# A change to a kernel

A Trainium2 kernel in raw Bass. Each change is traced through the code before it is run; then its result is given, and at the end why.

## The inputs

From the reference program:

~~~python
kernel_name = 'mk_gnn_preln_d4_gnn_r8_034a32'
~~~

The reference program's inputs, by name, type and shape:

~~~text
x: float32 [6250, 128]
src: int32 [100000]
dst: int32 [100000]
edge_attr_64: float32 [100000, 64]
edge_weight: float32 [100000]
edge_weight1: float32 [100000, 1]
L0_gnn_Wf1: float32 [1, 64]
L0_gnn_bf1: float32 [64]
L0_gnn_Wf2: float32 [64, 64]
L0_gnn_bf2: float32 [64]
L0_gnn_Wi1: float32 [128, 128]
L0_gnn_bi1: float32 [128]
L0_gnn_Wi2: float32 [128, 128]
L0_gnn_bi2: float32 [128]
L0_gnn_gamma: float32 [128]
L0_gnn_beta: float32 [128]
L0_gnn_mov_mean: float32 [128]
L0_gnn_mov_var: float32 [128]
L1_gnn_W: float32 [2, 128, 128]
L1_gnn_att_src: float32 [2, 128]
L1_gnn_att_dst: float32 [2, 128]
L1_gnn_bias: float32 [2, 128]
L1_gnn_gamma: float32 [2, 128]
L1_gnn_beta: float32 [2, 128]
L2_gnn_global_state: float32 [64]
L2_gnn_Wm1: float32 [128, 256]
L2_gnn_bm1: float32 [128]
L2_gnn_Wm2: float32 [128, 128]
L2_gnn_bm2: float32 [128]
L2_gnn_Wu1: float32 [128, 320]
L2_gnn_bu1: float32 [128]
L2_gnn_Wu2: float32 [128, 128]
L2_gnn_bu2: float32 [128]
L2_gnn_ln_g: float32 [128]
L2_gnn_ln_b: float32 [128]
L3_gnn_W: float32 [128, 128]
L3_gnn_att_src: float32 [8, 16]
L3_gnn_att_dst: float32 [8, 16]
L3_gnn_bias: float32 [128]
~~~

## The kernel

This version passes the check below. Parts that the changes do not touch are left out, as marked.

~~~python
from contextlib import ExitStack, contextmanager
import concourse.bass as bass
from concourse import mybir
F32 = mybir.dt.float32
I32 = mybir.dt.int32
BF16 = mybir.dt.bfloat16
ALU = mybir.AluOpType
ACT = mybir.ActivationFunctionType
AX = mybir.AxisListType
P = 128
N = 6250
E = 100000
D = 128
EA = 64
NF = 64
NODE_TILES = -(-N // P)
# ... lines 17 to 20 left out
FULL = N // P
REST = N - FULL * P
EP, EC = 128, 784
WHOLE = E // EP
SPILL = E - EP * WHOLE
G = 8
MAX_TILES = (E + NODE_TILES * (P - 1)) // P
NT = -(-MAX_TILES // (2 * G)) * 2 * G
ITERS = NT // (2 * G)
SLOTS = NT * P
# ... lines 31 to 36 stand in the diff
CH = EC // CHUNKS
CR = CH // (2 * SC)
RW = 72
R_DLOC, R_SRC, R_POS, R_W, R_SLOC = 64, 65, 66, 67, 68
AW = D + 8
# ... lines 42 to 48 left out
class Steps:
    def __init__(self, eng, sem, start=0):
        self.eng, self.sem, self.start, self.n = eng, sem, start, 0
    def then(self, ins):
        ins.then_inc(self.sem, 1)
        self.n += 1
        self.eng.wait_ge(self.sem, self.start + self.n)
def later(i):
    return not (isinstance(i, int) and i == 0)
def looped(eng, n, body):
    body(0, True)
    with eng.Fori(1, n) as i:
        body(i, False)
def gnn(nc, a, out):
    ctx = ExitStack()
    names = [0]
    def sem(name):
        names[0] += 1
        return nc.alloc_semaphore(name=f"{name}_{names[0]}")
    @contextmanager
    def stage_of_work():
        before = nc.snapshot_sems()
# ... lines 71 to 73 left out
    def dram(name, shape, dt=F32):
        return nc.dram_tensor(name, shape, dt, kind="Internal").ap()
    def sbuf(stack, name, shape, dt=F32):
        names[0] += 1
        return stack.enter_context(nc.sbuf_tensor(f"{name}_{names[0]}", shape, dt))
    rec_d = dram("edge_records", [SLOTS, RW])
# ... lines 80 to 85 stand in the diff
            return sbuf(ctx, name, shape, dt)
        bank = [ctx.enter_context(nc.psum_tensor(f"bank{i}", [P, 512], F32)) for i in range(8)]
        iota_row = sb("iota_row", [P, P])
# ... lines 89 to 91 left out
        src_ix = sb("src_ix", [P, NT + DEEP * G], I32)
        tile_of_d = sb("tile_of_d", [1, NTP], I32)
        acc_of_d = sb("acc_of_d", [1, NTP], I32)
        acc_of_s = sb("acc_of_s", [1, NTP], I32)
# ... lines 96 to 101 left out
        rows = [edge_buf[:, h * G * AW:(h + 1) * G * AW].rearrange("p (j w) -> p j w", j=G) for h in range(2)]
# ... lines 103 to 155 left out
        def setup():
# ... lines 157 to 175 left out
            row = [carve(acc_arena, [EP, EC], I32) for q in range(2)]
# ... lines 177 to 213 left out
            with stage_of_work():
                attr_in, meta_in, scattered = ([sem(f"{n}{h}") for h in range(2)] for n in ("attr_in", "meta_in", "scattered"))
                tick, cleared, root_asked, root_done, chunk_ready, chunk_steps, x_in, msgs_padded = (
                    sem(n) for n in ("tick", "cleared", "root_asked", "root_done", "chunk_ready", "chunk_steps", "x_in",
                                     "msgs_padded"))
                attr_v = a["edge_attr_64"][0:EP * WHOLE].rearrange("(p c) w -> p c w", c=WHOLE)
                spill_set = sem("spill_set")
# ... lines 221 to 224 left out
                nodes_in = sem("nodes_in")
                consts, pads, edges_in, weights_in, filled, steps_v, steps_p = (
                    sem("consts"), sem("pads"), sem("edges_in"), sem("weights_in"), sem("filled"),
                    sem("steps_v"), sem("steps_p"))
                loop_a, loop_b, loop_c, counts_ready, offs_in_psum = (
                    sem(n) for n in ("loop_a", "loop_b", "loop_c", "counts_ready", "offs_in_psum"))
                src_keys, sign_sums = sem("src_keys"), sem("sign_sums")
                filt_ready, cos_ready, upto_ready, upto_turned, reached_ready, tiles_counted = (
                    sem(n) for n in ("filt_ready", "cos_ready", "upto_ready", "upto_turned", "reached_ready", "tiles_counted"))
                tanh_ready, tanh_used = ([sem(f"{n}{h}") for h in range(2)] for n in ("tanh_ready", "tanh_used"))
                masked_s, slots_s, heads_in, att_ready, filter_taken = (
                    sem(n) for n in ("masked_s", "slots_s", "heads_in", "att_ready", "filter_taken"))
                wT_ready, wT_copied, cvec_ready, steps_a = sem("wT_ready"), sem("wT_copied"), sem("cvec_ready"), sem("steps_a")
                x_zero, bnv, bns = sem("x_zero"), sem("bnv"), sem("bns")
                NW = len(vec) + len(mat) + 7 + 9 + len(bias_row)
                with nc.Block() as block:
                    @block.sync
                    def _(sp):
# ... lines 243 to 271 left out
                        sp.dma_start(X[0:REST, FULL, :], a["x"][FULL * P:N, :]).then_inc(x_in, 16)
                        sp.wait_ge(pads, 1)
                        sp.dma_start(rec_d.rearrange("(k p j) w -> p k (j w)", p=P, j=G),
                                     pad_rec[:, :].unsqueeze(1).to_broadcast([P, NT // G, G * RW])).then_inc(filled, 16)
# ... lines 276 to 282 left out
                        def body(i, first):
                            if not isinstance(i, int):
                                pad_messages(i * part - part, part)
                            for h in range(2):
# ... lines 287 to 293 left out
                                else:
                                    sp.dma_start(rec[h][:, :, 0:EA],
                                                 attr_v[:, bass.ds((2 * i + h) * SC, SC), :]).then_inc(attr_in[h], 16)
# ... lines 297 to 341 left out
                        def body(i, first):
                            for h in range(2):
                                pool.wait_ge(loop_b, i * 12 + 8)
                                nc.gpsimd.tensor_tensor(cums[h][:, 1, :], cums[h][:, 1, :], eqs[h][:, 1, :], ALU.mult).then_inc(masked_s, 1)
                                pool.wait_ge(masked_s, i * 2 + h + 1)
                                if not (first and h == 0):
                                    pool.wait_ge(slots_s, i * 2 + h)
                                nc.gpsimd.tensor_tensor(pos[1][:, 0:CH], pos[1][:, 0:CH], cums[h][:, 1, :], ALU.add) \
                                    .then_inc(slots_s, 1)
# ... lines 351 to 372 left out
                        def body(i, first, last=False):
                            for h in range(2):
                                pe.wait_ge(tanh_ready[h], i * 2 + 2)
                                for q in range(2):
                                    ins = nc.tensor.matmul(bank[6 + q][0:EP, 0:EC // 2], diag[h][0:EP, 0:EP],
                                                           th[h][:, q * (EC // 2):(q + 1) * (EC // 2)],
                                                           start=first and h == 0, stop=last and h == 1)
                                ins.then_inc(tanh_used[h], 1)
# ... lines 381 to 416 left out
                    def _(act):
                        st = Steps(act, steps_a)
                        act.wait_ge(src_keys, 1)
                        def sign_round(i, first):
                            for h in range(2):
# ... lines 422 to 424 left out
                                nc.scalar.activation(equal[2 * h + 1], key[1], ACT.Sign, scale=-1.0,
                                                     bias=sign_at[:, bass.ds(b, 1)],
                                                     accum_out=signs[:, bass.ds(b + 1, 1)]).then_inc(sign_sums, 1)
                        looped(act, NB2 // 2, sign_round)
                        act.wait_ge(filt_ready, 1)
                        def body(i, first):
                            for h in range(2):
                                if not first:
                                    act.wait_ge(tanh_used[h], i)
                                f = i * 2 + h
                                nc.scalar.activation(diag[h], ident[:, :], ACT.Copy, scale=wf2_sum[:, bass.ds(f, 1)]) \
                                    .then_inc(tanh_ready[h], 1)
                                nc.scalar.activation(th[h], wt, ACT.Tanh, bias=fbias[0:EP, bass.ds(f, 1)],
                                                     scale=fscale[0:EP, bass.ds(f, 1)]).then_inc(tanh_ready[h], 1)
# ... lines 439 to 452 left out
                        def rounds(lo, hi):
                            def body(i, first):
                                for h in range(2):
                                    if first:
                                        act.wait_ge(cleared, 2)
                                    else:
                                        act.wait_ge(scattered[h], i * (16 * SC))
                                    nc.scalar.copy(rec[h][:, :, EA:EA + 5], meta[:, bass.ds((2 * i + h) * SC, SC), :]) \
                                        .then_inc(meta_in[h], 1)
                                    nc.scalar.copy(ixs[h], row[0][:, bass.ds((2 * i + h) * SC, SC)]).then_inc(meta_in[h], 1)
# ... lines 463 to 481 left out
                    def _(dve):
# ... lines 483 to 501 left out
                        def count_round(i, first):
                            for h in range(2):
# ... lines 504 to 506 left out
                                v.tensor_scalar(equal[2 * h], key[0], iota_row[0:EP, bass.ds(b, 1)], 0.0,
                                                ALU.is_equal, ALU.add, accum_out=count[0][:, bass.ds(b, 1)]).then_inc(loop_a, 1)
# ... lines 509 to 647 left out
        class Dense:
            def __init__(self, work, roots=0, on_pool=None):
                steps, pool_steps, pool_done, asked, done = (
                    sem(n) for n in ("dense_steps", "pool_steps", "pool_done", "asked", "done"))
# ... lines 652 to 685 left out
        def node_product(srcs, ws, after, before=None, normed=None, cols=D, w2=None, bias=None, store=None,
                         behind=None):
            k = len(srcs)
            norm_done, ready, turned, turned_sb, in_hid, hid_ready, prod, taken, steps, stored = (
                sem(n) for n in ("norm_done", "ready", "turned", "turned_sb", "in_hid", "hid_ready", "prod", "taken", "steps", "stored"))
            turns = 2 if k == 1 else 1
            dve_copies = normed is not None and before is None
            with nc.Block() as block:
# ... lines 694 to 717 left out
                if store:
                    @block.sync
                    def _(sp):
                        table, rows_out, words = store
# ... lines 722 to 733 left out
                def _(pe):
# ... lines 735 to 746 left out
                    def first(g):
# ... lines 748 to 804 left out
        def softplus_product(src, w1, bias, w2, before, after):
            flat = [t[:, :, :].rearrange("p b f -> p (b f)") for t in (XI, Y)]
            words = GN * P
            ready, turned, turned_sb, in_hid, z_out, absolute, exps, logs, halves, prod, taken, steps = (
                sem(n) for n in ("ready", "turned", "turned_sb", "in_hid", "z_out", "absolute", "exps", "logs", "halves",
                                 "prod", "taken", "steps"))
            half_groups = (0, NG // 2, NG)
            half = [slice(half_groups[n] * words, half_groups[n + 1] * words) for n in range(2)]
            with nc.Block() as block:
# ... lines 814 to 864 left out
                def _(act):
# ... lines 866 to 879 left out
                    for n in range(2):
                        nc.scalar.activation(flat[1][:, half[n]], flat[1][:, half[n]], ACT.Exp, bias=zero1[:, :], scale=-1.0) \
                            .then_inc(exps, 1)
                    for n in range(2):
                        act.wait_ge(exps, n + 1)
                        nc.scalar.activation(flat[1][:, half[n]], flat[1][:, half[n]], ACT.Ln, bias=one1[:, :]).then_inc(logs, 1)
        one1 = sb("one1", [P, 1])
        HALVES = ROUNDS * DEEP
        Yflat = Y[:, :, :].rearrange("p b f -> p (b f)")
# ... lines 889 to 894 stand in the diff
        adc = sb("adc", [P, NBP * 48], BF16)
        turned_buf = sb("turned_buf", [P, DEEP * G * P // 2])
        words = G * P // 2
        ohbT = [turned_buf[:, q * words:(q + 1) * words].bitcast(BF16) for q in range(DEEP)]
        attrT = [turned_buf[0:EA, h * G * P:(h + 1) * G * P] for h in range(2)]
        pk = sb("pk", [P, G, 16])
        poolt, spt = sem("pool_tick"), sem("sync_tick")
        Hflat = H[:, :, :].rearrange("p b w -> p (b w)")
        def tiles_of_half(t):
            return t.rearrange("p (j n) -> p j n", j=G)
        def onehot(h, loc):
            return nc.vector.tensor_tensor(tiles_of_half(oh[h]), bank[4][:, 0:P].unsqueeze(1).to_broadcast([P, G, P]),
                                           loc.to_broadcast([P, G, P]), ALU.is_equal)
        sums = [ACC[:, :, :].rearrange("p b w -> p (b w)"), Hflat]
        def node_tiles(engine, tiles, n, halves=1):
            return nc.values_load_multi_w_load_instructions(
                tiles[0:1, bass.ds(n * G, halves * G)], engines=[engine], min_val=0,
                max_val=(NODE_TILES - 1) * (AW if tiles is not tile_of_d else 1),
                skip_runtime_bounds_check_because="setup cuts them at NODE_TILES - 1")[1]
        def known(n, least):
            return not isinstance(n, int) or n >= least
        class Places:
            def __init__(self, sets, per_bank):
                self.sets, self.per_bank, self.banks = sets, per_bank, -(-G // per_bank)
# ... lines 919 to 922 left out
        def sum_tiles(pe, n, q, places, onehots, messages, w, added):
            if known(n, places.sets):
# ... lines 925 to 931 left out
        def add_to(dve, n, q, places, accs, at, w, summed, signals, added):
            dve.wait_ge(summed, signals)
# ... lines 934 to 940 left out
        def layer0_dst_pass():
            rec_in, scaled, sent, kept, oh_out, turned_out = (
                [sem(f"{n}{h}") for h in range(2)] for n in ("rec_in", "scaled", "sent", "kept", "oh_out", "turned_out"))
            oh_ready, pe_done, ohT_ready, narrowed, psum_free = (
                sem(n) for n in ("oh_ready", "pe_done", "ohT_ready", "narrowed", "psum_free"))
            cleared = sem("cleared")
            fields = XI[:, :, :].rearrange("p b f -> p (b f)")[:, 0:NT * 5].rearrange("p (t k) -> p t k", k=5)
            rec_v = rec_d.rearrange("(k p j) w -> k p (j w)", p=P, j=G)
            with nc.Block() as block:
                @block.sync
                def _(sp):
                    def keep_onehots(i, h):
                        sp.wait_ge(oh_ready, 2 * i + h + 1)
                        sp.sem_inc(spt, 1)
# ... lines 955 to 957 left out
                        sp.sem_inc(spt, 1)
                        sp.dma_start(turned_d[bass.ds(2 * i + h, 1)].rearrange("k p w -> (k p) w"), ohbT[h]) \
                            .then_inc(turned_out[h], 16)
                    def body(i, first):
                        for h in range(2):
                            if not first:
                                sp.wait_ge(kept[h], i)
                                sp.sem_inc(spt, 1)
                            sp.dma_start(recs[h][:, :, :].rearrange("p j w -> p (j w)"),
                                         rec_v[bass.ds(2 * i + h, 1)].rearrange("k p w -> (k p) w")).then_inc(rec_in[h], 16)
                            if h:
                                keep_onehots(i, 0)
                            elif not first:
                                keep_onehots(i - 1, 1)
# ... lines 972 to 977 left out
                def _(dve):
                    def prepare(i, h):
                        t = i * 2 * G + h * G
                        dve.wait_ge(rec_in[h], i * 16 + 16)
                        nc.vector.tensor_copy(fields[:, bass.ds(t, G), :], recs[h][:, :, EA:EA + 5]).then_inc(kept[h], 1)
                        dve.wait_ge(kept[h], i + 1)
                        if later(i):
                            dve.wait_ge(pe_done, i * 2 + h - 1)
                            dve.wait_ge(oh_out[h], i * 16)
                        onehot(h, fields[:, bass.ds(t, G), 0:1]).then_inc(oh_ready, 1)
                    def finish(i, h):
# ... lines 989 to 996 left out
                        dve.wait_ge(pe_done, i * 2 + h + 2)
# ... lines 998 to 1004 left out
                    for h in range(2):
                        nc.vector.memset(rows[h][:, :, D:D + 8], 0.0).then_inc(cleared, 1)
# ... lines 1007 to 1011 left out
                    def body(i, last):
                        for h in range(2):
                            nh, step = ahead(h)
                            if not (last and h == 1):
                                prepare(i + step, nh)
                            finish(i, h)
# ... lines 1018 to 1026 left out
                def _(pe):
# ... lines 1028 to 1035 left out
                    def pick(i, h):
# ... lines 1037 to 1045 left out
                        ins.then_inc(pe_done, 1)
                    turn(0, 0).then_inc(pe_done, 1)
                    def body(i, last):
                        for h in range(2):
                            nh, step = ahead(h)
                            if not (last and h == 1):
                                turn(i + step, nh)
                            pick(i, h)
# ... lines 1054 to 1058 left out
                def _(act):
                    nc.scalar.copy(ACC[:, :, :], zero1[:, :].unsqueeze(2).to_broadcast([P, NBP, AW]))
                    def copy_turned(i, h):
                        if later(i):
                            act.wait_ge(turned_out[h], i * 16)
                        act.wait_ge(pe_done, i * 2 + h + 1)
                        for n in range(2):
                            at = slice(n * 512, n * 512 + 512)
                            nc.scalar.copy(ohT[h][:, at], bank[n][:, :]).then_inc(ohT_ready, 1)
                            nc.scalar.copy(ohbT[h][:, at], bank[n][:, :]).then_inc(narrowed, 1)
                    looped(act, ITERS, lambda i, first: [copy_turned(i, h) for h in range(2)])
                @block.gpsimd
                def _(pool):
                    with pool.Fori(0, ITERS) as i:
                        for h in range(2):
                            pool.wait_ge(scaled[h], i * 4 + 4)
                            pool.sem_inc(poolt, 1)
                            for j in range(G):
                                pool.indirect_dma_start(
                                    msg_d, bass.IndirectOffsetOnAxis(ap=ixr[h][:, j:j + 1], axis=0),
                                    rows[h][:, j, 0:MW], None, bounds_check=SLOTS - 1, oob_is_err=False).then_inc(sent[h], 16)
                    for h in range(2):
                        pool.wait_ge(sent[h], 16 * G * ITERS)
        gmax, gmax_all = sb("gmax", [P, 8]), sb("gmax_all", [P, 8])
        def layer0_src_pass():
# ... lines 1084 to 1090 stand in the diff
            sent_msgs = [t[:, q * G * MW:(q + 1) * G * MW] for t in places for q in range(t.shape[1] // (G * MW))][0:deep]
            by_tile = [m.rearrange("p (j w) -> p j w", w=MW) for m in sent_msgs]
            onehots = [oh[q % oh_deep] for q in range(deep)]
            rounds = HALVES // deep
            by_vector = deep - 1
            with nc.Block() as block:
                @block.sync
                def _(sp):
                    def body(i, first):
                        for q in range(deep):
                            n = i * deep + q
                            if not first:
                                sp.wait_ge(summed, n - deep + 1)
# ... lines 1104 to 1110 stand in the diff
                        for q in range(by_vector):
                            n = i * deep + q
                            if known(n, oh_deep):
                                pool.wait_ge(summed, n - oh_deep + 1)
                                pool.sem_inc(poolt, 1)
                            pool.wait_ge(msg_in[q], i * 16 + 16)
                            pool.sem_inc(poolt, 1)
                            nc.gpsimd.tensor_tensor(tiles_of_half(onehots[q]), iota_row[:, :].unsqueeze(1).to_broadcast([P, G, P]),
                                                    by_tile[q][:, :, D:D + 1].to_broadcast([P, G, P]), ALU.subtract) \
                                .then_inc(apart[q], 1)
                    looped(pool, rounds, body)
                    nc.gpsimd.memset(gmax[:, :], 0.0).then_inc(gmax_set, 1)
                    pool.wait_ge(gmax_set, 1)
                    pool.partition_all_reduce(gmax_all[:, :], gmax[:, :], P, bass.bass_isa.ReduceOp.max).then_inc(gmax_set, 1)
                    pool.wait_ge(gmax_set, 2)
                @block.scalar
                def _(act):
                    def body(i, first):
                        for q in range(by_vector):
                            act.wait_ge(apart[q], i + 1)
                            nc.scalar.activation(onehots[q], onehots[q], ACT.Abs, bias=zero1[:, :]).then_inc(distance[q], 1)
                            act.wait_ge(distance[q], i + 1)
                            nc.scalar.activation(onehots[q], onehots[q], ACT.Relu, bias=one1[:, :], scale=-1.0) \
                                .then_inc(oh_ready[q], 1)
                    looped(act, rounds, body)
                @block.vector
                def _(dve):
# ... lines 1138 to 1141 left out
                    def onehot_here(i, q):
                        dve.wait_ge(msg_in[q], i * 16 + 16)
                        dve.wait_ge(summed, i * deep + q - oh_deep + 1)
# ... lines 1145 to 1147 left out
                    def body(i, first):
                        for pair in range(deep // 2):
                            n = i * deep + 2 * pair
                            at = node_tiles(mybir.EngineType.DVE, acc_of_s, n, 2)
                            for k in range(2):
                                add_to(dve, n + k, 2 * pair + k, two_sets, sums, at[k * G:k * G + G], D, summed, n + k + 1, added)
                            if 2 * pair + 1 == by_vector - oh_deep:
                                onehot_here(i, by_vector)
                    looped(dve, rounds, body)
                @block.tensor
                def _(pe):
                    def body(i, first):
                        for q in range(deep):
                            n = i * deep + q
                            pe.wait_ge(oh_ready[q], i + 1)
                            sum_tiles(pe, n, q, two_sets, onehots[q], by_tile[q], D, added).then_inc(summed, 1)
# ... lines 1164 to 1176 stand in the diff
        def by_head(t, heads):
            return t[:, 0:NBP * heads].rearrange("p (b k) -> p b k", k=heads)
        def each_half(eng, body):
            for q in range(DEEP):
                body(0, q, q)
            with eng.Fori(1, ROUNDS - 1) as r:
                for q in range(DEEP):
                    body(r, q, r * DEEP + q)
            for q in range(DEEP):
                body(ROUNDS - 1, q, (ROUNDS - 1) * DEEP + q)
        def exists(n):
            return not isinstance(n, int) or n < HALVES
        def gat_pass(table, heads, meanwhile):
            w, c = D + heads, D // heads
            ad, ps_self, as3 = by_head(a_dst, heads), by_head(den, heads), H[:, :, D:D + heads]
# ... lines 1192 to 1195 left out
            maxed, reduced, asked, exped, parts_ready = (
                sem(n) for n in ("maxed", "reduced", "asked", "exped", "parts_ready"))
# ... lines 1198 to 1218 left out
                return bank[q % 2][:, 384:384 + G * heads].rearrange("p (j k) -> p j k", k=heads)
            rows_in, ix_ready, oh_in, turned_in = ([sem(f"{n}{q}") for q in range(DEEP)] for n in
                                                   ("rows_in", "ix_ready", "oh_in", "turned_in"))
            pe_done, logits, probs, msg_ready, zst, added, node_steps = (
                sem(n) for n in ("pe_done", "logits", "probs", "msg_ready", "zst", "added", "node_steps"))
            with nc.Block() as block:
                @block.sync
                def _(sp):
                    def load(r, q, n):
                        if isinstance(n, int) and n == 2:
                            sp.wait_ge(parts_ready, 1)
                        if known(n, DEEP):
                            sp.wait_ge(pe_done, n - DEEP + 1)
                            sp.sem_inc(spt, 1)
                        sp.dma_start(ohbT[q], turned_d[bass.ds(n, 1)].rearrange("k p w -> (k p) w")).then_inc(turned_in[q], 16)
                        if known(n, DEEP):
# ... lines 1235 to 1248 stand in the diff
                    bounds_and_parts(dve, nc.vector, then)
                    dve.wait_ge(exped, 2)
                    meanwhile(nc.vector, then)
                    def half(r, q, n):
                        dve.wait_ge(rows_in[q], r * (16 * G) + 16 * G)
                        if not known(n, 1):
                            dve.wait_ge(pe_done, 1)
                        if known(n, 2):
                            dve.wait_ge(probs, (n - 1) * exps)
                        zz = z[q % 2][:, :, 0:heads]
# ... lines 1259 to 1262 left out
                        st.then(nc.vector.tensor_tensor(zz, ring[q][:, :, D:w], ps[:, :, 0:heads], ALU.add))
# ... lines 1264 to 1266 left out
                        if known(n, 1):
                            add_sums(dve, n - 1, q - 1, two_sets, sums[0:1], acc_of_d, w, pe_done, n + 1, added)
                        if heads > 1:
                            dve.wait_ge(probs, (n + 1) * exps)
                            split = "p j (k c) -> p j k c"
                            nc.vector.tensor_tensor(ring[q][:, :, 0:D].rearrange(split, c=c),
                                                    ring[q][:, :, 0:D].rearrange(split, c=c),
                                                    weights(q).unsqueeze(3).to_broadcast([P, G, heads, c]),
                                                    ALU.mult).then_inc(msg_ready, 1)
                    each_half(dve, half)
                    add_sums(dve, HALVES - 1, DEEP - 1, two_sets, sums[0:1], acc_of_d, w, pe_done, HALVES + 1, added)
                @block.scalar
                def _(act):
                    for q in range(DEEP):
                        copy_index(0, q, ix_ready)
# ... lines 1282 to 1285 left out
                    def half(r, q, n):
                        act.wait_ge(logits, n + 1)
                        if heads > 1:
                            nc.scalar.activation(weights(q), z[q % 2][:, :, 0:heads], ACT.Exp, bias=zero1[:, :]) \
                                .then_inc(probs, 1)
                        nc.scalar.activation(ring[q][:, :, D:w], z[q % 2][:, :, 0:heads], ACT.Exp, bias=zero1[:, :]) \
                            .then_inc(probs, 1)
                        if heads == 1:
                            act.wait_ge(probs, n + 1)
                            for j in range(G):
                                ins = nc.scalar.activation(ring[q][:, j, 0:D], ring[q][:, j, 0:D], ACT.Copy,
                                                           scale=ring[q][:, j, D:D + 1])
                            ins.then_inc(msg_ready, 1)
                        copy_index(r + 1, q, ix_ready)
                    each_half(act, half)
                @block.tensor
                def _(pe):
                    def pick(r, q, n):
                        at = node_tiles(mybir.EngineType.PE, tile_of_d, n)
                        pe.wait_ge(turned_in[q], r * 16 + 16)
                        for j in range(G):
                            ins = nc.tensor.matmul(picks(q)[:, j * 6 * heads:(j + 1) * 6 * heads],
                                                   ohbT[q][:, j * P:j * P + P], adc[:, bass.ds(at[j] * (6 * heads), 6 * heads)],
# ... lines 1309 to 1312 left out
                    pick(0, 1, 1).then_inc(pe_done, 1)
                    def half(r, q, n):
                        pe.wait_ge(*((msg_ready, n + 1) if heads > 1 else (logits, n + 1)))
                        if exists(n + 2):
                            pick(r + (q + 2) // DEEP, (q + 2) % DEEP, n + 2)
                        pe.wait_ge(oh_in[q], r * 16 + 16)
                        pe.wait_ge(msg_ready, n + 1)
                        sum_tiles(pe, n, q, two_sets, oh[q], ring[q], w, added).then_inc(pe_done, 1)
                    each_half(pe, half)
        def mlp_pass(table, meanwhile):
            w = D + 1
            rows_in, ix_ready, ones_in, oh_in = ([sem(f"{n}{q}") for q in range(DEEP)] for n in
                                                 ("rows_in", "ix_ready", "ones_in", "oh_in"))
            rec_in = [sem(f"rec_in{h}") for h in range(2)]
            pe_tick, node_steps = sem("pe_tick"), sem("node_steps")
            first_turn, edge_done, at_ready, added_rows, hid_ready, summed, added = (
                sem(n) for n in ("first_turn", "edge_done", "at_ready", "added_rows", "hid_ready", "summed", "added"))
            rec_v = rec_d.rearrange("(k p j) w -> k p (j w)", p=P, j=G)
# ... lines 1331 to 1338 stand in the diff
                        h = q % 2
                        if known(n, 2):
                            sp.wait_ge(edge_done, n - 2 if known(n, 4) else 1)
                            sp.sem_inc(spt, 1)
                        sp.dma_start(recs[h][:, :, :].rearrange("p j w -> p (j w)"),
                                     rec_v[bass.ds(n, 1)].rearrange("k p w -> (k p) w")).then_inc(rec_in[h], 16)
                        if known(n, DEEP):
# ... lines 1346 to 1352 stand in the diff
                        dve.wait_ge(rows_in[q], r * (16 * G) + 16 * G)
                        dve.wait_ge(edge_done, n + 1)
                        for k in range(2):
                            hv = ring[q][:, 4 * k:4 * k + 4, 0:D]
                            nc.vector.tensor_tensor(hv, hv, bank[2 + k][:, :].rearrange("p (j f) -> p j f", f=D),
                                                    ALU.add).then_inc(added_rows, 1)
                        if known(n, 1):
                            add_sums(dve, n - 1, q - 1, one_set, sums[0:1], acc_of_d, w, summed, n, added)
                    for q in range(DEEP):
                        nc.vector.memset(ring[q][:, :, D:D + 8], 1.0).then_inc(ones_in[q], 1)
                        dve.wait_ge(ones_in[q], 1)
                    meanwhile(nc.vector, Steps(dve, node_steps).then)
                    each_half(dve, half)
                    add_sums(dve, HALVES - 1, DEEP - 1, one_set, sums[0:1], acc_of_d, w, summed, HALVES, added)
                @block.scalar
                def _(act):
                    def copy_attr(n, q):
                        if known(n, 1):
                            act.wait_ge(edge_done, n)
# ... lines 1372 to 1375 left out
                    for q in range(DEEP):
                        copy_index(0, q, ix_ready)
                    copy_attr(0, 0)
                    copy_attr(1, 1)
                    def half(r, q, n):
                        act.wait_ge(added_rows, n * 2 + 2)
                        nc.scalar.activation(ring[q][:, :, 0:D], ring[q][:, :, 0:D], ACT.Relu, bias=zero1[:, :]) \
                            .then_inc(hid_ready, 1)
                        copy_index(r + 1, q, ix_ready)
                        if exists(n + 2):
                            copy_attr(n + 2, q)
                    each_half(act, half)
                @block.tensor
                def _(pe):
                    for q in range(DEEP):
                        pe.wait_ge(ones_in[q], 1)
                    def turn_attr(r, q, n):
# ... lines 1393 to 1396 left out
                        pe.sem_inc(pe_tick, 1)
# ... lines 1398 to 1413 left out
                    def half(r, q, n):
                        if exists(n + 2):
                            turn_attr(r + (q + 2) // DEEP, (q + 2) % DEEP, n + 2)
                        if exists(n + 1):
                            edge_part(q + 1, n + 1).then_inc(edge_done, 1)
                        pe.wait_ge(oh_in[q], r * 16 + 16)
                        pe.wait_ge(hid_ready, n + 1)
                        sum_tiles(pe, n, q, one_set, oh[q], ring[q], w, added).then_inc(summed, 1)
                    each_half(pe, half)
        def gat_product(l, heads, table, normed, before=None):
# ... lines 1424 to 1461 left out
        def norm_into_x(t, gamma):
            norm_done, steps, asked, done = (sem(n) for n in ("norm_done", "steps", "asked", "done"))
# ... lines 1464 to 1560 left out
        with stage_of_work():
# ... lines 1562 to 1566 left out
            written, steps = sem("written"), sem("steps")
            parts = [slice(n * GN * 3, (n + 1) * GN * 3) for n in range(3)] + [slice(GN * 9, NBP)]
            part_ready = [sem(f"part_ready{n}") for n in range(4)]
# ... lines 1570 to 1573 left out
            with nc.Block() as block:
# ... lines 1575 to 1581 left out
                def _(sp):
                    for n, tiles in enumerate(parts):
                        whole = min(tiles.stop, FULL)
                        sp.wait_ge(part_ready[n], 1)
                        sp.dma_start(out[tiles.start * P:whole * P, :].rearrange("(b p) f -> p b f", p=P),
                                     X[:, tiles.start:whole, :]).then_inc(written, 16)
                    sp.dma_start(out[FULL * P:N, :], X[0:REST, FULL, :]).then_inc(written, 16)
                    sp.wait_ge(written, 16 * (len(parts) + 1))
def kernel(**inputs):
# ... lines 1591 to 1595 left out
    arrays, args = {}, {}
    for name, value in inputs.items():
# ... lines 1598 to 1601 left out
        args[name] = nc.dram_tensor(f"in_{name}_dram", v.shape, _mybir.dt.from_np(v.dtype), kind="ExternalInput").ap()
# ... lines 1603 to 1606 left out
~~~

## The check

Each version is built for the chip and then run in the instruction-level simulator with its race detector on. The run must end, and the outputs must be finite and agree with the reference within bounds. A version can fail by a data race, a semaphore race, a deadlock, NaN or inf, wrong values, a read of memory that it has not written, or a refusal by the build. The simulator fills memory that was never written with NaN and refuses most reads of bytes that still belong to an earlier tile.

## Change 1, to the kernel above

~~~diff
--- before.py
+++ after.py
@@ -31,6 +31,8 @@
 NTP = NT + G
 DEEP = 4
 ROUNDS = ITERS * 2 // DEEP
+SPANS = ROUNDS // 2
+SPAN = 2 * DEEP
 SC = 14
 CHUNKS = 7
 NO_NODE = 63 * P
@@ -80,6 +82,8 @@
     msg_d = dram("layer0_messages", [SLOTS, MW])
     oh_d = dram("onehots", [NT // G, P, G * P])
     turned_d = dram("onehots_turned", [NT // G, P, G * P], BF16)
+    named_d = dram("rows_named", [SPANS, P], I32)
+    staged_d = dram("rows_staged", [SPANS, P, D + 8])
     tab_d = [dram(f"node_table{i}", [NBP * P, w]) for i, w in enumerate((D + 1, D + 1, D, D + 8))]
     with ctx:
         def sb(name, shape, dt=F32):
@@ -889,6 +893,7 @@
         oh = [Yflat[:, q * G * P:(q + 1) * G * P] for q in range(DEEP)]
         ohT = [oh[2 + h] for h in range(2)]
         ixr = [sb(f"ixr{q}", [P, G], I32) for q in range(DEEP)]
+        named = sb("named", [1, P], I32)
         ring = rows + [Yflat[:, 4 * G * P + h * G * AW:4 * G * P + (h + 1) * G * AW].rearrange("p (j w) -> p j w", j=G)
                        for h in range(DEEP - 2)]
         z = [sb(f"z{h}", [P, G, 8]) for h in range(2)]
@@ -1084,7 +1089,7 @@
             deep, oh_deep = 8, 4
             msg_in, apart, distance, oh_ready = ([sem(f"{n}{q}") for q in range(deep)] for n in
                                                  ("msg_in", "apart", "distance", "oh_ready"))
-            gmax_set = sem("gmax_set")
+            gmax_set, named_out = sem("gmax_set"), sem("named_out")
             summed, added, odd_cleared, iota_in_psum = (sem(n) for n in ("summed", "added", "odd_cleared", "iota_in_psum"))
             msg_v = msg_d.rearrange("(k p j) w -> k p (j w)", p=P, j=G)
             places = [XI[:, :, :].rearrange("p b f -> p (b f)"), edge_buf[:, :]]
@@ -1104,7 +1109,10 @@
                                 sp.sem_inc(spt, 1)
                             sp.dma_start(sent_msgs[q], msg_v[bass.ds(n, 1)].rearrange("k p w -> (k p) w")) \
                                 .then_inc(msg_in[q], 16)
+                    last_tiles = src_ix[:, 0:NT].rearrange("p (s t) -> p s t", s=SPANS)[:, :, SPAN * G - 1]
+                    sp.dma_start(named_d.rearrange("s p -> p s"), last_tiles).then_inc(named_out, 16)
                     looped(sp, rounds, body)
+                    sp.wait_ge(named_out, 16)
                 @block.gpsimd
                 def _(pool):
                     def body(i, first):
@@ -1164,13 +1172,63 @@
                     looped(pe, rounds, body)
         def copy_index(r, q, ix_ready):
             nc.scalar.copy(ixr[q][:, :], src_ix[:, bass.ds((r * DEEP + q) * G, G)]).then_inc(ix_ready[q], 1)
-        def gather_rows(pool, r, q, first, table, w, summed, signals, ix_ready, rows_in):
+        def gather_spans(pool, *args):
+            def two_rounds(i, first):
+                for k in range(2):
+                    for q in range(DEEP):
+                        tiles = G - 1 if k == 1 and q == DEEP - 1 and not first else G
+                        gather_rows(pool, i * 2 + k, q, first and k == 0, tiles, *args)
+            looped(pool, SPANS, two_rounds)
+        class NamedRows:
+            def __init__(self, sp, table, w, rows_in):
+                self.sp, self.table, self.w, self.rows_in = sp, table, w, rows_in
+                self.staged, self.named_in = sem("staged"), [sem(f"named_in{h}") for h in range(2)]
+            def read_names(self, i, h):
+                at = slice(h * P // 2, (h + 1) * P // 2)
+                self.sp.dma_start(named[0:1, at], named_d[bass.ds(i, 1), at]).then_inc(self.named_in[h], 16)
+            def stage(self, i, m, more):
+                rows, h = P // SPAN, m * 2 // SPAN
+                if m % (SPAN // 2) == 0:
+                    self.sp.wait_ge(self.named_in[h], i * 16 + 16)
+                for first in range(m * rows, (m + 1) * rows, G):
+                    at = nc.values_load_multi_w_load_instructions(
+                        named[0:1, first:first + G], engines=[mybir.EngineType.SP], min_val=0, max_val=N - 1,
+                        skip_runtime_bounds_check_because="they are the edges' sources or a pad's row, both under N")[1]
+                    for j in range(G):
+                        self.sp.dma_start(staged_d[bass.ds(i + 1, 1), first + j, 0:self.w],
+                                          self.table[bass.ds(at[j], 1), 0:self.w]).then_inc(self.staged, 16)
+                if more and (m + 1) % (SPAN // 2) == 0:
+                    self.read_names(i + 2, h)
+            def deliver(self, i, ring_free, least):
+                self.sp.wait_ge(self.staged, i * (16 * P))
+                self.sp.wait_ge(ring_free, least)
+                self.sp.sem_inc(spt, 1)
+                self.sp.dma_start(ring[DEEP - 1][:, G - 1, 0:self.w],
+                                  staged_d[bass.ds(i, 1), :, 0:self.w].rearrange("k p w -> (k p) w")) \
+                    .then_inc(self.rows_in[DEEP - 1], 16)
+            def with_loads(self, load, ring_free, signals):
+                def span(i, stages, more):
+                    for m in range(SPAN):
+                        n = i * SPAN + m
+                        load(i * 2 + m // DEEP, m % DEEP, n)
+                        if stages:
+                            self.stage(i, m, more)
+                    if known(i, 1):
+                        self.deliver(i, ring_free, n - DEEP + signals)
+                for h in range(2):
+                    self.read_names(1, h)
+                span(0, True, True)
+                with self.sp.Fori(1, SPANS - 2) as i:
+                    span(i, True, True)
+                span(SPANS - 2, True, False)
+                span(SPANS - 1, False, False)
+        def gather_rows(pool, r, q, first, tiles, table, w, summed, signals, ix_ready, rows_in):
             if not first:
                 pool.wait_ge(summed, r * DEEP + q - DEEP + signals)
                 pool.sem_inc(poolt, 1)
             pool.wait_ge(ix_ready[q], r + 1)
             pool.sem_inc(poolt, 1)
-            for j in range(G):
+            for j in range(tiles):
                 pool.indirect_dma_start(ring[q][:, j, 0:w], None, table,
                                         bass.IndirectOffsetOnAxis(ap=ixr[q][:, j:j + 1], axis=0)).then_inc(rows_in[q], 16)
         a_dst, den = sb("a_dst", [P, NBP * 8]), sb("den", [P, NBP * 8])
@@ -1235,14 +1293,13 @@
                             sp.wait_ge(pe_done, n - DEEP + 2)
                             sp.sem_inc(spt, 1)
                         sp.dma_start(oh[q], oh_d[bass.ds(n, 1)].rearrange("k p w -> (k p) w")).then_inc(oh_in[q], 16)
-                    each_half(sp, load)
+                    NamedRows(sp, table, w, rows_in).with_loads(load, pe_done, 2)
                 @block.gpsimd
                 def _(pool):
                     pool.wait_ge(maxed, 1)
                     pool.partition_all_reduce(gmax_all[:, 0:heads], gmax[:, 0:heads], P, bass.bass_isa.ReduceOp.max) \
                         .then_inc(reduced, 1)
-                    looped(pool, ROUNDS, lambda r, first: [gather_rows(pool, r, q, first, table, w, pe_done, 2, ix_ready, rows_in)
-                                                           for q in range(DEEP)])
+                    gather_spans(pool, table, w, pe_done, 2, ix_ready, rows_in)
                 @block.vector
                 def _(dve):
                     then = Steps(dve, node_steps).then
@@ -1331,8 +1388,7 @@
             with nc.Block() as block:
                 @block.gpsimd
                 def _(pool):
-                    looped(pool, ROUNDS, lambda r, first: [gather_rows(pool, r, q, first, table, D, summed, 1, ix_ready, rows_in)
-                                                           for q in range(DEEP)])
+                    gather_spans(pool, table, D, summed, 1, ix_ready, rows_in)
                 @block.sync
                 def _(sp):
                     def load(r, q, n):
@@ -1346,7 +1402,7 @@
                             sp.wait_ge(summed, n - DEEP + 1)
                             sp.sem_inc(spt, 1)
                         sp.dma_start(oh[q], oh_d[bass.ds(n, 1)].rearrange("k p w -> (k p) w")).then_inc(oh_in[q], 16)
-                    each_half(sp, load)
+                    NamedRows(sp, table, D, rows_in).with_loads(load, summed, 1)
                 @block.vector
                 def _(dve):
                     def half(r, q, n):
~~~

### Trace

1. The hunks in order.
   - Constants: `SPANS = ROUNDS // 2`, `SPAN = 2 * DEEP`.
   - DRAM: `named_d` [SPANS, P] I32 and `staged_d` [SPANS, P, D+8].
   - SBUF: `named` [1, P] I32.
   - `layer0_src_pass`: semaphore `named_out`, and a DMA of one `src_ix` column per span into `named_d`.
   - Helpers: `gather_spans`, `NamedRows` (semaphores `staged`, `named_in[0..1]`), and a `tiles` argument on `gather_rows`.
   - GAT pass: SP uses `with_loads(load, pe_done, 2)`, Pool uses `gather_spans`.
   - MLP pass: the same, with `summed` and 1.

2. Constants. MAX_TILES = (100000 + 49*127)//128 = 829, so NT = 832, ITERS = 52, ROUNDS = 26 and HALVES = 104. SPANS = 13 and SPAN = 8, so 13*8 = 104 halves and 13*64 = 832 tiles. Nothing is left over.

3. Who writes `named_d`? `src_ix[:, 0:NT]` split into 13 groups of 64, index 63, gives [128, 13]. It goes to `named_d` viewed as `p s`, so row s holds tile 64s+63 of every partition. These are 1664 four-byte elements, far below the 65,535 descriptors per engine. `sp.wait_ge(named_out, 16)` stands after a single DMA on that semaphore, so all the data has landed before the block ends. This closes.

4. Does the delivered tile match the omitted one? Pool omits the last tile when k=1, q=3 and i≥1. There r = 2i+1, so the index column is ((2i+1)*4+3)*8+7 = 64i+63. `deliver` fills `ring[DEEP - 1][:, G - 1, 0:self.w]` from `staged_d[i]`. For i=0 `first` is True, Pool gathers all 8, and `known(0, 1)` is False, so nothing is delivered. Each round's count on `rows_in[3]` is 7*16+16 = 128 or 8*16 = 128, as `r * (16 * G) + 16 * G` expects. Widths: w is at most 128+8 = 136, the width of `staged_d`.

5. `named` and `named_in`. Two initial reads fetch row 1. In span i, m=0..3 use names 0..63 (h=0) and m=4..7 use names 64..127 (h=1). The wait `named_in[h]` ≥ 16i+16 comes after i+1 reads of that half, and the next read is issued only after that wait. So only one read per semaphore is ever in flight, and the count is exact. Span 0 reads row 2, span 10 reads row 12, and span 11 has `more` False. Span 11 waits for 192 = 12 reads, and 12 were issued.

   Can the refill overwrite names still in use? The eight values go into SP registers, and the DMAs using them are issued, before SP reaches `self.read_names(i + 2, h)`. No path back to the old bytes appears in the code.

6. Do the moved waits form a cycle? `deliver` for GAT waits for `pe_done` ≥ n-4+2 with n=8i+7, which is 8i+5. The omitted Pool gather uses r*4+q-4+2 = 8i+5 too. PE reaches 8i+5 after half 8i+3, which does not need the delivered tile. The preceding `load` of n=8i+7 already waits for this same value. For MLP, `summed` ≥ 8i+4 likewise equals the Pool value. Loads for n+1 follow `deliver` and are needed only by later halves. No cycle shows.

7. WAR on the ring tile: the old contents of `ring[3]` are read by the matmul of half n-4 = 8i+3, whose increment makes the 8i+5 (GAT) or 8i+4 (MLP). The wait covers it. MLP's ones lie in columns D and up, and the delivery touches 0:D.

8. Now `staged`. The writer is
   `self.sp.dma_start(staged_d[bass.ds(i + 1, 1), first + j, 0:self.w], ...).then_inc(self.staged, 16)`.
   It is issued for 16 rows per m, 128 per span, so 128*16 = 2048 increments per span on one semaphore. The reader is guarded by
   `self.sp.wait_ge(self.staged, i * (16 * P))`.

   By hand:
   - Span 0 issues the 128 rows of `staged_d[1]`, 2048 increments; there is no wait on `staged`.
   - Span 1 issues the 128 rows of `staged_d[2]` at m=0..7, so 4096 increments are issued. Only then does `deliver(1)` wait for 2048.
   - Span 6: rows 1..7 are issued, 14336 increments in all, and the wait is 12288.
   - Span 11: rows 1..12 are issued, 24576 in all, and the wait is 22528.
   - Span 12: no staging, and the wait is 12*2048 = 24576, the full total.

9. Can the 2048 in span 1 be met while a row of `staged_d[1]` is still in flight? 256 DMAs have been issued on that semaphore, and the wait asks for half of the total. One missing row of span 1 leaves its 16 increments short, and any completed row of `staged_d[2]` supplies them. The Trainium skill's DMA page states exactly this hazard: completion is not FIFO per issuing engine, and when DMAs in flight share one semaphore a later one's early increments can fill an earlier one's count. It asks for one semaphore per in-flight slot.

10. Does another wait order the span-1 rows before `deliver(1)`? SP's waits between are those of `load` (`pe_done`, `parts_ready` in GAT; `edge_done`, `summed` in MLP), the two `named_in` waits, and `ring_free`. In span 1 none of them counts a staging DMA's increments, and `named_in` counts only reads of `named_d`. Later deliveries depend on earlier `deliver` waits, which have the same slack. The `sem_inc(spt, 1)` is on SP itself and proves nothing about landed data. By the Trainium skill's DMA page, the same queue alone does not order a DMA that reads what an earlier one wrote; its advice is to wait on the earlier one's completion semaphore. The suspicion about the wait's count stands.

11. Contrast with `rows_in[q]`: round r+1's gathers into a slot wait for `pe_done`/`summed`, which come after DVE has consumed the full count of round r. Increments of two rounds never mix there. `staged` has no such gate, nor two alternating semaphores like `named_in[h]`.

12. Remaining places. `staged_d` has a separate row per span, so no WAR arises within a pass. The next pass begins after this block, whose last delivery DVE must have waited for. `named` adds 512 bytes per partition; the total cannot be formed from the printed lines. The lines storing the tables are partly left out, but MLP's Pool gathers also begin without a wait on the table.

13. Weighing. Indices, counts, widths and the ring guard agree. The fault is the wait `staged` ≥ 2048i in spans 1 to 11, which increments for row i+1 can meet in place of those for row i. It is present on every such delivery and first met in span 1 of the first pass using `NamedRows`. The ambiguous wait comes before the read of `staged_d[i]`. The forecast is a semaphore race, with the data race as the less likely label.

Verdict before the run: it fails with a semaphore race (chance of passing: 12 in 100).

### Result

The version was refused by the build.

~~~text
ValueError: Your last dimension for rows_named ap.ap=[[1, 128], [128, 13]] isn't contiguous! This results in O(n) DMAs for 1 element each. Fix or silence with `dma_start(..., allow_slow_non_contiguous=True)` or `with nc.allow_non_contiguous_dma(reason=...)`, which add [1, 1] padding
  line 1660, in kernel: gnn(nc, args, out)
  line 1545, in gnn: layer0_src_pass()
  line 1102, in layer0_src_pass: @block.sync
  line 1113, in _: sp.dma_start(named_d.rearrange("s p -> p s"), last_tiles).then_inc(named_out, 16)
~~~

## Why change 1 failed

Another version passed the same check. Against the failing version (the hunks that bear on the fault; 11 others are left out):

~~~diff
--- before.py
+++ after.py
@@ -1110,7 +1110,7 @@
                             sp.dma_start(sent_msgs[q], msg_v[bass.ds(n, 1)].rearrange("k p w -> (k p) w")) \
                                 .then_inc(msg_in[q], 16)
                     last_tiles = src_ix[:, 0:NT].rearrange("p (s t) -> p s t", s=SPANS)[:, :, SPAN * G - 1]
-                    sp.dma_start(named_d.rearrange("s p -> p s"), last_tiles).then_inc(named_out, 16)
+                    sp.dma_start(named_d.rearrange("s p -> p s"), last_tiles, allow_slow_non_contiguous=True).then_inc(named_out, 16)
                     looped(sp, rounds, body)
                     sp.wait_ge(named_out, 16)
                 @block.gpsimd
@@ -1200,17 +1201,19 @@
                 if more and (m + 1) % (SPAN // 2) == 0:
                     self.read_names(i + 2, h)
             def deliver(self, i, ring_free, least):
-                self.sp.wait_ge(self.staged, i * (16 * P))
                 self.sp.wait_ge(ring_free, least)
                 self.sp.sem_inc(spt, 1)
                 self.sp.dma_start(ring[DEEP - 1][:, G - 1, 0:self.w],
                                   staged_d[bass.ds(i, 1), :, 0:self.w].rearrange("k p w -> (k p) w")) \
-                    .then_inc(self.rows_in[DEEP - 1], 16)
+                    .then_inc(self.handed, 16)
             def with_loads(self, load, ring_free, signals):
                 def span(i, stages, more):
                     for m in range(SPAN):
                         n = i * SPAN + m
                         load(i * 2 + m // DEEP, m % DEEP, n)
+                        if m == 0 and known(i, 1):
+                            self.sp.wait_ge(self.staged, i * (16 * P))
+                            self.sp.sem_inc(spt, 1)
                         if stages:
                             self.stage(i, m, more)
                     if known(i, 1):
~~~

The cause is `sp.dma_start(named_d.rearrange("s p -> p s"), last_tiles).then_inc(named_out, 16)`. `named_d` is [SPANS, P] = [13, 128], row-major. Viewed as `p s`, its step is 1 over 128 partitions and 128 over 13 spans, which is the message's `[[1, 128], [128, 13]]`. The last dimension therefore jumps 128 elements each time.

The source `last_tiles` is strided as well: it takes one column in every `SPAN * G` = 64. Every contiguous run is one I32 element, 128 * 13 = 1664 of them. In this raw Bass kernel the builder raises a `ValueError` on such a last dimension unless the caller opts in. That refusal rule comes from the message. The Trainium skill's DMA page supports the reason: a non-contiguous last dimension lowers to one descriptor per element.

In the repair, `allow_slow_non_contiguous=True` removes the error. It silences the check rather than reshaping the access: the elements and addresses named in the code are unchanged, and the message says the option adds `[1, 1]` padding. The objection is to cost, and the copy is issued once, outside `looped(sp, rounds, body)`.

On a chip. The build refuses this version, so no program exists and nothing reaches a chip.

The trace in hindsight. Step 3 went wrong. It wrote out the view `p s` and counted "1664 four-byte elements" correctly, then tested that count only against the 65,535-descriptor limit and closed. It assumed that a DMA whose elements are all separate would be accepted without an opt-in. The strides 128 and 64 on the last dimensions, read from the shape of `named_d` and from `[:, :, SPAN * G - 1]`, and the absence of any allowance on the call would have shown the problem. The build comes before the simulator, so this is met ahead of any race.

Steps 8 to 10 describe a second fault, which no run of the failing version reached (not run). Their numbers recount correctly: 4096 increments issued against a wait for 2048 in span 1. The passing version does not have it: `self.sp.wait_ge(self.staged, i * (16 * P))` now stands at `m == 0`, before span i stages anything, so exactly i * 2048 increments have been issued.

To carry over. When a change adds a `dma_start` with a rearranged or column-picked operand, write out [step, count] for both sides and check that the last dimension has step 1 or that the call carries the builder's explicit allowance, before checking descriptor counts or semaphores.
